# A change to a kernel

A Trainium2 kernel in Tile for eight cores. Each change is traced through the code before it is run; then its result is given, and at the end why.

## The inputs

From the reference program:

~~~python
kernel_name = 'mk_perceiver_d1_seqx_r4_b1bd10'
~~~

The reference program's inputs, by name, type and shape, before any split over the cores:

~~~text
x: bfloat16 [32, 64, 256]
ctx_1024: bfloat16 [32, 1601, 256]
L0_xattn_ws_w: bfloat16 [256, 4096]
L0_xattn_sa_wq: bfloat16 [256, 256]
L0_xattn_sa_wk: bfloat16 [256, 256]
L0_xattn_sa_wv: bfloat16 [256, 256]
L0_xattn_qa_q: bfloat16 [64, 256]
L0_xattn_qa_wk: bfloat16 [256, 256]
L0_xattn_qa_wv: bfloat16 [256, 256]
L0_xattn_mn_w: bfloat16 [64, 256]
L0_xattn_hn_w: bfloat16 [64, 256]
L0_attn_Wq: bfloat16 [256, 256]
L0_attn_bq: bfloat16 [256]
L0_attn_Wk1: bfloat16 [256, 256]
L0_attn_bk1: bfloat16 [256]
L0_attn_Wk2: bfloat16 [256, 256]
L0_attn_bk2: bfloat16 [256]
L0_attn_Wv1: bfloat16 [256, 256]
L0_attn_bv1: bfloat16 [256]
L0_attn_Wv2: bfloat16 [256, 256]
L0_attn_bv2: bfloat16 [256]
L0_attn_g1: bfloat16 [16]
L0_attn_g2: bfloat16 [16]
L0_attn_g3: bfloat16 [16]
L0_attn_g4: bfloat16 [16]
L0_attn_ln_g: bfloat16 [256]
L0_attn_ln_b: bfloat16 [256]
L0_attn_Wo: bfloat16 [256, 256]
L0_attn_bo: bfloat16 [256]
L0_ffn_router_weight: bfloat16 [8, 256]
L0_ffn_router_bias: bfloat16 [8]
L0_ffn_gate_up_proj: bfloat16 [8, 1024, 256]
L0_ffn_gate_up_proj_bias: bfloat16 [8, 1024]
L0_ffn_down_proj: bfloat16 [8, 256, 512]
L0_ffn_down_proj_bias: bfloat16 [8, 256]
~~~

## The kernel

This version passes the check below.

~~~python
import math
from contextlib import ExitStack
import concourse.bass as bass
import concourse.tile as tile
from concourse import mybir
BF = mybir.dt.bfloat16
F32 = mybir.dt.float32
AF = mybir.ActivationFunctionType
OP = mybir.AluOpType
AX = mybir.AxisListType
ALL8 = ("core_a", "core_b", "hbm")
GROUPS = [list(range(8))]
PRE = "L0_attn_"
def input_shard_spec():
    spec = {
        "x": (ALL8, None, None),
        "ctx_1024": (ALL8, None, None),
        "L0_xattn_ws_w": (None, ALL8),
        "L0_ffn_gate_up_proj": (ALL8, None, None),
        "L0_ffn_down_proj": (ALL8, None, None),
    }
    for w in ("Wq", "Wk1", "Wv1", "Wk2", "Wv2", "Wo"):
        spec[PRE + w] = (ALL8, None)
    return spec
class Pinned:
    def __init__(self, tc, eng):
        self.tc, self.eng, self.on = tc, eng, True
    def __getattr__(self, name):
        f = getattr(self.eng, name)
        def call(*a, **k):
            r = f(*a, **k)
            return self.tc.keep_in_program_order(r) if self.on and hasattr(r, "ins") else r
        return call
def kernel(tc, ins, outs):
    nc = tc.nc
    out = outs[0]
    G, SP = nc.gpsimd, nc.sync
    PE, V, A = Pinned(tc, nc.tensor), Pinned(tc, nc.vector), Pinned(tc, nc.scalar)
    GP = Pinned(tc, nc.gpsimd)
    NE = 3072
    O_DN = 2048
    NW = 1024
    NA = 384
    CH = ((0, 104), (104, 97))
    with (
        tc.tile_pool(name="const", bufs=1) as cp,
        tc.tile_pool(name="work", bufs=2) as wp,
        tc.tile_pool(name="ps", bufs=2, space=bass.MemoryType.PSUM) as pm,
        tc.tile_pool(name="chain", bufs=2, space=bass.MemoryType.PSUM) as pc,
        tc.tile_pool(name="pacc", bufs=2, space=bass.MemoryType.PSUM) as pa,
        tc.tile_pool(name="tp", bufs=2, space=bass.MemoryType.PSUM) as pt_,
    ):
        def T(shape, dt, name):
            return cp.tile(shape, dt, name=name)
        ph1 = ExitStack()
        p1 = ph1.enter_context(tc.tile_pool(name="ph1", bufs=1))
        early = ExitStack()
        ep = early.enter_context(tc.tile_pool(name="early", bufs=1))
        def T1(shape, dt, name):
            return p1.tile(shape, dt, name=name)
        def TE(shape, dt, name):
            return ep.tile(shape, dt, name=name)
        def mmps(name):
            return pm.tile([128, 512], F32, name=name, tag="mm")
        def chps(name):
            return pc.tile([128, 512], F32, name=name, tag="ch")
        def chtp(name):
            return pc.tile([128, 1024], BF, name=name, tag="ch")
        def accps(name):
            return pa.tile([128, 512], F32, name=name, tag="acc")
        def tpps(name):
            return pt_.tile([128, 1024], BF, name=name, tag="tp")
        A.preload_act_table_set("exp_and_others")
        ws = TE([128, 2, 512], BF, "ws")
        wkq = TE([128, 2, 256], BF, "wkq")
        wvq = TE([128, 2, 256], BF, "wvq")
        qaq = TE([64, 256], BF, "qaq")
        ctxn0 = T1([104, 4, 2048], BF, "ctxn0")
        ctxn1 = T1([97, 4, 2048], BF, "ctxn1")
        ctx = ins["ctx_1024"]
        def ld_ctx(eng, b):
            eng.dma_start(ctxn0[:, b, :], ctx[b, 0:832, :].rearrange("(n r) d -> n (r d)", r=8))
            eng.dma_start(ctxn1[0:96, b, :], ctx[b, 832:1600, :].rearrange("(n r) d -> n (r d)", r=8))
        wa = TE([128, 256], BF, "wa")
        wb = TE([64, 256], BF, "wb")
        gun = T1([128, 8, 256], BF, "gun")
        dnn = T1([128, 2, 512], BF, "dnn")
        xt = T([128, 2, 256], BF, "xt")
        mnw = T([128, 256], BF, "mnw")
        hnw = T([128, 256], BF, "hnw")
        NB = 1024 + 256 + 8
        brow = T([128, NB], BF, "brow")
        prow = T([128, 128], BF, "prow")
        gcol = T([16, 4], BF, "gcol")
        rwn = T([8, 256], BF, "rwn")
        dbn = T([8, 256], BF, "dbn")
        SP.dma_start(qaq[:], ins["L0_xattn_qa_q"][:, :])
        SP.dma_start(wkq[:], ins["L0_xattn_qa_wk"][:, :].rearrange("(a p) m -> p a m", p=128))
        SP.dma_start(ws[:], ins["L0_xattn_ws_w"][:, :].rearrange("(a p) m -> p a m", p=128))
        ld_ctx(SP, 0)
        SP.dma_start(ctxn1[96:97, :, 0:256], ctx[:, 1600, :].unsqueeze(0))
        ident = T([128, 128], BF, "ident")
        GP.memset(ident[:], 1.0)
        GP.affine_select(out=ident[:], in_=ident[:], compare_op=OP.is_equal, fill=0.0, base=0, pattern=[[-1, 128]], channel_multiplier=1)
        for i, w in enumerate(("Wq", "Wk1", "Wv1", "Wk2")):
            GP.dma_start(wa[32 * i:32 * i + 32, :], ins[PRE + w][:, :])
        for i, w in enumerate(("Wv2", "Wo")):
            GP.dma_start(wb[32 * i:32 * i + 32, :], ins[PRE + w][:, :])
        V.memset(prow[:], 0.0)
        A.dma_start(wvq[:], ins["L0_xattn_qa_wv"][:, :].rearrange("(a p) m -> p a m", p=128))
        for i in range(4):
            SP.dma_start(gcol[:, i:i + 1], ins[PRE + "g%d" % (i + 1)][:].unsqueeze(1))
        A.dma_start(prow[0:64, :], ins["L0_ffn_gate_up_proj_bias"][:, :].rearrange("e (a p) -> (e a) p", p=128))
        for i, w in enumerate(("bq", "ln_g", "ln_b")):
            A.dma_start(prow[64 + 2 * i:66 + 2 * i, :], ins[PRE + w][:].rearrange("(a p) -> a p", p=128))
        A.dma_start(rwn[:], ins["L0_ffn_router_weight"][:, :])
        ld_ctx(SP, 1)
        SP.dma_start(xt[:], ins["x"][:, :, :].rearrange("(t b) n d -> (b n) t d", t=2))
        for h in range(2):
            SP.dma_start(mnw[64 * h:64 * h + 64, :], ins["L0_xattn_mn_w"][:, :])
            SP.dma_start(hnw[64 * h:64 * h + 64, :], ins["L0_xattn_hn_w"][:, :])
        V.memset(brow[:], 0.0)
        for i, w in enumerate(("bk1", "bv1", "bk2", "bv2", "bo")):
            SP.dma_start(brow[0:1, 256 * i:256 * i + 256], ins[PRE + w][:].unsqueeze(0))
        SP.dma_start(brow[0:1, 1280:1288], ins["L0_ffn_router_bias"][:].unsqueeze(0))
        SP.dma_start(dbn[:], ins["L0_ffn_down_proj_bias"][:, :])
        idbig = TE([128, 2, 256], BF, "idbig")
        idl = T([128, 2, 32], BF, "idl")
        CT = T1([128, 16, 4, 202], BF, "CT")
        e0 = T([128, 128], BF, "e0")
        bones = T([128, 128], F32, "bones")
        Pp = [T([128, 202], BF, "Pp%d" % t) for t in range(2)]
        mhalf = T([128, 1], F32, "mhalf")
        V.memset(idbig[:], 0.0)
        for h in range(2):
            GP.tensor_copy(idbig[:, h, 128 * h:128 * h + 128], ident[:])
        pid = nc.scalar.partition_id()
        A.copy(idl[:], idbig[:, :, bass.ds(pid * 32, 32)])
        def early_consts():
            V.memset(CT[:, 2:16, :, 200:201], 0.0)
            V.memset(bones[:], 0.0)
            for h in range(2):
                V.memset(bones[64 * h:64 * h + 64, 64 * h:64 * h + 64], 1.0 / 16384.0)
            for t in range(2):
                V.memset(Pp[t][:], 0.0)
            V.memset(mhalf[:], -0.5)
        evn = [0]
        def evac(dst, src):
            evn[0] += 1
            if evn[0] % 2:
                V.tensor_copy(dst, src)
            else:
                A.copy(dst, src)
        rhsR = TE([128, 2, 320], BF, "rhsR")
        qaqT = TE([128, 2, 64], BF, "qaqT")
        p = tpps("p_q")
        for h in range(2):
            PE.transpose(p[:, 64 * h:64 * h + 64], qaq[:, 128 * h:128 * h + 128], ident[0:64, 0:64])
        V.tensor_copy(qaqT[:], p[:, 0:128].rearrange("p (a b) -> p a b", a=2))
        p = mmps("p_qt")
        for m in range(2):
            for h in range(2):
                PE.matmul(p[:, 64 * m:64 * m + 64], wkq[:, h, 128 * m:128 * m + 128], qaqT[:, h, :], start=(h == 0), stop=(h == 1))
        V.tensor_copy(rhsR[:, :, 256:320], p[:, 0:128].rearrange("p (a b) -> p a b", a=2))
        gs = T1([128, 4, 64], BF, "gs")
        w2s = T1([128, NW], BF, "w2s")
        was = T1([128, NA], BF, "was")
        es = T1([128, NE], BF, "es")
        gall = T1([128, 8, 256], BF, "gall")
        w2all = T1([128, 8, NW], BF, "w2all")
        wat = T([128, 8, NA], BF, "wat")
        wall = T([128, 8, NE], BF, "wall")
        bc = ExitStack()
        cc = bc.enter_context(tc.collective(replica_groups=GROUPS, shared_outs=[gall[:], w2all[:], wat[:], wall[:]], sems=4))
        def bcast(i, dst, src):
            inc = cc.remote_dma_broadcast_einops(dst[:], src, remote_sem=cc.sems[i], repeat="R p f -> S p R f")
            if i < 3:
                tc.keep_in_program_order(cc.last_trigger)
            return lambda: cc.wait_inc(cc.sems[i], inc, acquire=[dst[:]])
        p = mmps("p_g")
        for ft in range(4):
            for m in range(2):
                PE.matmul(p[:, 64 * ft:64 * ft + 64], ws[:, m, 128 * ft:128 * ft + 128], rhsR[:, m, 256:320], start=(m == 0), stop=(m == 1))
        V.tensor_copy(gs[:], p[:, 0:256].rearrange("p (a b) -> p a b", a=4))
        wait_g = bcast(0, gall, gs[:].rearrange("p a b -> p (a b)"))
        ld_ctx(GP, 2)
        ld_ctx(GP, 3)
        E16 = T([16, 256], BF, "E16")
        GP.memset(E16[:], 1.0)
        GP.affine_select(out=E16[:], in_=E16[:], compare_op=OP.is_ge, fill=0.0, base=0, pattern=[[1, 256]], channel_multiplier=-16)
        GP.affine_select(out=E16[:], in_=E16[:], compare_op=OP.is_ge, fill=0.0, base=15, pattern=[[-1, 256]], channel_multiplier=16)
        p = tpps("p_wv")
        for m in range(2):
            for h in range(2):
                PE.transpose(p[:, (2 * m + h) * 128:(2 * m + h + 1) * 128], wvq[:, h, 128 * m:128 * m + 128], ident[:])
        evac(rhsR[:, :, 0:256], p[:, 0:512].rearrange("p (a b) -> p a b", a=2))
        for f2 in range(2):
            p = mmps("p_w2")
            for ft in (2 * f2, 2 * f2 + 1):
                for m in range(2):
                    PE.matmul(p[:, 256 * (ft % 2):256 * (ft % 2) + 256], ws[:, m, 128 * ft:128 * ft + 128], rhsR[:, m, 0:256], start=(m == 0), stop=(m == 1))
            evac(w2s[:, 512 * f2:512 * f2 + 512], p[:])
        wait_w2 = bcast(1, w2all, w2s[:])
        def prep_wa():
            p = tpps("p_wa")
            pv = p[:, 0:384].rearrange("p (c w i) -> p c w i", c=2, w=6)
            for ch in range(2):
                PE.transpose(p[:, 192 * ch:192 * ch + 128], wa[:, 128 * ch:128 * ch + 128], ident[:])
                PE.transpose(p[:, 192 * ch + 128:192 * ch + 192], wb[:, 128 * ch:128 * ch + 128], ident[0:64, 0:64])
            esw = was[:].rearrange("p (c w i) -> p c w i", c=2, w=6)
            V.tensor_tensor(out=esw[:, :, 0:5, :], in0=pv[:, :, 0:5, :], in1=idl[:].unsqueeze(2).to_broadcast([128, 2, 5, 32]), op=OP.add)
            V.tensor_copy(esw[:, :, 5, :], pv[:, :, 5, :])
            return bcast(2, wat, was[:])
        waits = []
        def prep_expert():
            for dh in range(2):
                yield
                p = tpps("p_gu")
                for j in range(8):
                    PE.transpose(p[:, 128 * j:128 * j + 128], gun[:, j, 128 * dh:128 * dh + 128], ident[:])
                evac(es[:, 1024 * dh:1024 * dh + 1024], p[:])
            yield
            p = tpps("p_dn")
            for it in range(4):
                for dt in range(2):
                    PE.transpose(p[:, it * 256 + dt * 128:it * 256 + dt * 128 + 128], dnn[:, dt, 128 * it:128 * it + 128], ident[:])
            evac(es[:, O_DN:O_DN + 1024], p[:])
            waits.append(bcast(3, wall, es[:]))
        def ctx_T(b, ks=(0, 4, 8, 12)):
            for k0 in ks:
                yield
                p = tpps("p_ct")
                pv = p[:, 0:808].rearrange("p (k n) -> p k n", k=4)
                for kk in range(4):
                    k = k0 + kk
                    L = 97 if k < 2 else 96
                    PE.transpose(pv[:, kk, 0:104], ctxn0[:, b, 128 * k:128 * k + 128], ident[0:104, 0:104])
                    PE.transpose(pv[:, kk, 104:104 + L], ctxn1[0:L, b, 128 * k:128 * k + 128], ident[0:L, 0:L])
                if k0 == 0:
                    evac(CT[:, 0:2, b, 0:201], pv[:, 0:2, 0:201])
                    evac(CT[:, 2:4, b, 0:200], pv[:, 2:4, 0:200])
                else:
                    evac(CT[:, k0:k0 + 4, b, 0:200], pv[:, :, 0:200])
        def w2tile(k, ab):
            return 4 * ab + k // 4, k % 4
        PT = [T([104, 2, 2, 2, 64], BF, "PT%d" % t) for t in range(2)]
        def scores(t, sc):
            for k in range(16):
                if k % 4 == 0:
                    yield
                for ab in range(2):
                    R, ft = w2tile(k, ab)
                    for j in range(2):
                        PE.matmul(sc[64 * j:64 * j + 64, 0:200], gall[:, R, ft * 64:ft * 64 + 64],
                                  CT[:, k, 2 * t + j, ab:ab + 200], start=(k == 0 and ab == 0), stop=(k == 15 and ab == 1))
        def softmax(t, sc):
            mx = wp.tile([128, 1], F32, name="mx")
            V.tensor_reduce(out=mx[:], in_=sc[:, 0:200], axis=AX.X, op=OP.max)
            nb = wp.tile([128, 1], F32, name="nb")
            V.tensor_scalar(out=nb[:], in0=mx[:], scalar1=-1.0 / 16, scalar2=None, op0=OP.mult)
            pe = wp.tile([128, 200], F32, name="pe")
            sm = wp.tile([128, 1], F32, name="sm")
            A.activation(pe[:], sc[:, 0:200], AF.Exp, bias=nb[:], scale=1.0 / 16, accum_out=sm[:])
            V.reciprocal(sm[:], sm[:])
            V.tensor_scalar(out=Pp[t][:, 1:201], in0=pe[:], scalar1=sm[:], scalar2=None, op0=OP.mult)
        def probs_T(t):
            p = tpps("p_pt")
            for c, (m0, L) in enumerate(CH):
                for ab in range(2):
                    PE.transpose(p[0:L, (2 * c + ab) * 128:(2 * c + ab + 1) * 128], Pp[t][:, m0 + 1 - ab:m0 + 1 - ab + L], ident[:])
            for c, (m0, L) in enumerate(CH):
                for j in range(2):
                    evac(PT[t][0:L, c, j, :, :], p[0:L, 256 * c:256 * c + 256].rearrange("p (a j q) -> p j a q", a=2, j=2)[:, j])
        xln = T([128, 2, 256], F32, "xln")
        def rsig(dst, src, eps):
            l = wp.tile([128, 1], F32, name="lnt")
            V.tensor_scalar(out=l[:], in0=src, scalar1=eps, scalar2=None, op0=OP.add)
            G.tensor_tensor(out=dst, in0=l[:], in1=mhalf[:], op=OP.pow)
        def lnorm(dst, src):
            st = wp.tile([128, 6], F32, name="st")
            V.bn_stats(out=st[:], in_=src)
            mv = wp.tile([128, 2], F32, name="mv")
            V.bn_aggr(out=mv[:], in_=st[:])
            rs = wp.tile([128, 1], F32, name="rs")
            rsig(rs[:], mv[:, 1:2], 1e-05)
            V.tensor_scalar(out=dst, in0=src, scalar1=mv[:, 0:1], scalar2=rs[:], op0=OP.subtract, op1=OP.mult)
        x1 = T([128, 2, 256], F32, "x1")
        def memory(t, mem):
            PWT = pwp.tile([128, 16, 2, 2, 64], BF, name="PWT")
            for k0 in range(0, 16, 2):
                p = mmps("pw") if t == 0 or k0 % 4 == 0 else pt_.tile([128, 512], F32, name="pw2", tag="tp")
                for kk in range(2):
                    k = k0 + kk
                    for j in range(2):
                        b = 2 * t + j
                        for c, (m0, L) in enumerate(CH):
                            if c == 1 and k >= 2:
                                L = 96
                            src = ctxn0 if c == 0 else ctxn1
                            o = (2 * kk + j) * 128
                            PE.matmul(p[:, o:o + 128], src[0:L, b, 128 * k:128 * k + 128],
                                      PT[t][0:L, c, j, :, :].rearrange("p a q -> p (a q)"), start=(c == 0), stop=(c == 1))
                pv = p[:].rearrange("p (k j a q) -> p k a j q", k=2, j=2, a=2)
                yield
                for kk in range(2):
                    evac(PWT[:, k0 + kk], pv[:, kk])
                for kk in range(2):
                    k = k0 + kk
                    for ab in range(2):
                        R, ft = w2tile(k, ab)
                        PE.matmul(mem[:, 0:256], PWT[:, k, ab].rearrange("p j q -> p (j q)"),
                                  w2all[:, R, ft * 256:ft * 256 + 256], start=(k == 0 and ab == 0), stop=(k == 15 and ab == 1))
        def rms_rstd(mem, col, ss):
            PE.matmul(mem[:, col:col + 1], bones[:], ss, start=True, stop=True)
            r = wp.tile([128, 1], F32, name="rr")
            rsig(r[:], mem[:, col:col + 1], 1.1920929e-07)
            return r
        def post_mem(t, mem):
            junk = wp.tile([128, 256], BF, name="junk")
            ss = wp.tile([128, 1], F32, name="ss")
            A.activation(junk[:], mem[:, 0:256], AF.Square, accum_out=ss[:])
            r = rms_rstd(mem, 256, ss[:])
            yield
            h = wp.tile([128, 256], F32, name="h")
            V.scalar_tensor_tensor(out=h[:], in0=mem[:, 0:256], scalar=r[:], in1=mnw[:], op0=OP.mult, op1=OP.mult)
            V.tensor_tensor(out=h[:], in0=h[:], in1=xln[:, t, :], op=OP.add)
            junk = wp.tile([128, 256], BF, name="junk")
            ss = wp.tile([128, 1], F32, name="ss2")
            A.activation(junk[:], h[:], AF.Square, accum_out=ss[:])
            yield
            hw = wp.tile([128, 256], F32, name="hw", bufs=1)
            V.tensor_tensor(out=hw[:], in0=h[:], in1=hnw[:], op=OP.mult)
            r = rms_rstd(mem, 257, ss[:])
            yield
            V.scalar_tensor_tensor(out=x1[:, t, :], in0=hw[:], scalar=r[:], in1=xt[:, t, :], op0=OP.mult, op1=OP.add)
        pcols = T([128, 70], F32, "pcols")
        bu1 = T([128, 32], F32, "bu1")
        bg1 = T([128, 32], F32, "bg1")
        gE = T([16, 2, 256], BF, "gE")
        gcf = T([16, 4], F32, "gcf")
        o16 = T([16, 128], BF, "o16")
        g13 = T([128, 512], BF, "g13")
        bo1 = T([128, 128], BF, "bo1")
        gp = T([128, 2, 4], F32, "gp")
        bqg = T([128, 2], F32, "bqg")
        mask4 = T([128, 512], BF, "mask4")
        rwT = T([128, 2, 8], BF, "rwT")
        def consts_g2():
            GP.memset(e0[:], 0.0)
            GP.memset(e0[0:1, :], 1.0)
            GP.memset(bo1[:], 0.0)
            for h in range(2):
                GP.memset(bo1[64 * h:64 * h + 64, 64 * h:64 * h + 64], 1.0)
        def consts_v():
            V.memset(o16[:], 1.0 / 64)
            V.tensor_copy(gcf[:], gcol[:])
            for i in range(2):
                V.tensor_scalar(out=gE[:, i, :], in0=E16[:], scalar1=gcf[:, 2 * i:2 * i + 1], scalar2=None, op0=OP.mult)
        def consts_p():
            p = tpps("p_pr")
            PE.transpose(p[:, 0:128], prow[:], ident[:])
            for dh in range(2):
                PE.transpose(p[:, 128 + 8 * dh:136 + 8 * dh], rwn[:, 128 * dh:128 * dh + 128], ident[0:8, 0:8])
            p2 = chps("p_og")
            for i in range(2):
                PE.matmul(p2[:, 256 * i:256 * i + 256], o16[:], gE[:, i, :], start=True, stop=True)
            p3 = chps("p_gp")
            for ch in range(2):
                PE.matmul(p3[:, 4 * ch:4 * ch + 4], E16[:, 128 * ch:128 * ch + 128], gcol[:], start=True, stop=True)
            PE.matmul(p3[:, 128:256], E16[:, 0:128], E16[:, 0:128], start=True, stop=True)
            V.tensor_copy(pcols[:], p[:, 0:70])
            V.tensor_copy(rwT[:], p[:, 128:144].rearrange("p (a b) -> p a b", a=2))
            return p2, p3
        def consts_e(p2, p3):
            V.tensor_scalar(out=bu1[:], in0=pcols[:, 0:64].rearrange("p (e u i) -> p e u i", e=8, u=2)[:, :, 1, :],
                            scalar1=1.0, scalar2=None, op0=OP.add)
            V.tensor_scalar(out=bg1[:], in0=pcols[:, 0:64].rearrange("p (e u i) -> p e u i", e=8, u=2)[:, :, 0, :],
                            scalar1=1.702, scalar2=None, op0=OP.mult)
            V.tensor_copy(g13[:], p2[:])
            V.tensor_copy(gp[:], p3[:, 0:8].rearrange("p (a b) -> p a b", a=2))
            for ch in range(2):
                V.tensor_scalar(out=bqg[:, ch:ch + 1], in0=pcols[:, 64 + ch:65 + ch], scalar1=gp[:, ch, 3:4], scalar2=gp[:, ch, 1:2], op0=OP.mult, op1=OP.add)
            for i in range(4):
                V.tensor_scalar(out=mask4[:, 128 * i:128 * i + 128], in0=p3[:, 128:256], scalar1=1.0 / 64, scalar2=None, op0=OP.mult)
        def W(w, ch):
            o = ch * 192 + w * 32
            return wat[:, :, o:o + 32]
        wqT = T([128, 2, 256], BF, "wqT")
        def mk_wq():
            for ch in range(2):
                G.tensor_copy(wqT[:, ch, :].rearrange("p (r i) -> p r i", r=8), W(0, ch))
        x2 = T([128, 2, 256], F32, "x2")
        hnT = T([128, 2, 256], BF, "hnT")
        acc = T([128, 2, 256], F32, "acc")
        cw = T([128, 2, 8], F32, "cw")
        def to_T(src, name, sc=None):
            p = chtp("p_t")
            for ch in range(2):
                PE.transpose(p[:, 128 * ch:128 * ch + 128], src[:, 128 * ch:128 * ch + 128], ident[:])
            return p
        def attn(t):
            xn = wp.tile([128, 256], BF, name="xn")
            yield
            lnorm(xn[:], x1[:, t, :])
            yield
            p = to_T(xn, "p_xn")
            yield
            xnT = wp.tile([128, 2, 128], BF, name="xnT")
            evac(xnT[:], p[:, 0:256].rearrange("p (a b) -> p a b", a=2))
            yield
            kv = wp.tile([128, 4, 256], BF, name="kv")
            for half in range(2):
                p = chps("p_kv")
                PE.matmul(p[:], e0[:], brow[:, 512 * half:512 * half + 512], start=True, stop=False)
                for ch in range(2):
                    o = ch * 192 + (1 + 2 * half) * 32
                    PE.matmul(p[:].rearrange("p (w r i) -> p r w i", w=2, r=8), xnT[:, ch, :],
                              wat[:, :, o:o + 64].rearrange("p r (w i) -> p r w i", w=2), start=False, stop=(ch == 1))
                yield
                ev = V.tensor_copy if half == 0 else A.copy
                ev(kv[:, 2 * half:2 * half + 2, :], p[:].rearrange("p (a b) -> p a b", a=2))
            yield
            sms, p12s = [], []
            for j in range(2):
                p = chps("p_s")
                r = slice(64 * j, 64 * j + 64)
                for i in range(2):
                    for ch in range(2):
                        c = slice(128 * ch, 128 * ch + 128)
                        PE.matmul(p[:, 256 * i + 128 * ch:256 * i + 128 * ch + 128], kv[r, 2 * i, c], kv[r, 2 * i + 1, c], start=True, stop=True)
                yield
                sm = wp.tile([128, 512], BF, name="smk")
                V.tensor_tensor(out=sm[:], in0=p[:], in1=mask4[:], op=OP.mult)
                p12 = wp.tile([128, 256], BF, name="p12")
                G.tensor_tensor(out=p12[:], in0=sm[:, 0:256], in1=sm[:, 256:512], op=OP.mult)
                sms.append(sm)
                p12s.append(p12)
            yield
            qT = wp.tile([128, 2, 128], BF, name="qT")
            qg = wp.tile([128, 2, 128], BF, name="qg")
            p = chps("p_qT")
            for oh in range(2):
                for ch in range(2):
                    PE.matmul(p[:, 128 * oh:128 * oh + 128], wqT[:, ch, 128 * oh:128 * oh + 128], xnT[:, ch, :], start=(ch == 0), stop=(ch == 1))
            for oh in range(2):
                A.activation(qT[:, oh, :], p[:, 128 * oh:128 * oh + 128], AF.Identity, bias=pcols[:, 64 + oh:65 + oh])
            for oh in range(2):
                A.activation(qg[:, oh, :], p[:, 128 * oh:128 * oh + 128], AF.Identity, bias=bqg[:, oh:oh + 1], scale=gp[:, oh, 3:4])
            yield
            p = chps("p_uv")
            for i in range(2):
                PE.matmul(p[:, 256 * i:256 * i + 256], bo1[:], kv[:, 3 - 2 * i, :], start=True, stop=True)
            uv = wp.tile([128, 512], BF, name="uvk")
            V.tensor_tensor(out=uv[:], in0=p[:], in1=g13[:], op=OP.mult)
            yield
            p = chps("p_o")
            for ch in range(2):
                for j in range(2):
                    q = slice(64 * j, 64 * j + 64)
                    PE.matmul(p[q, :].rearrange("p (i c e) -> p i c e", i=2, c=2)[:, :, ch, :], qT[:, ch, q],
                              sms[j][:].rearrange("p (i c e) -> p i c e", i=2, c=2)[:, :, ch, :], start=True, stop=True)
            yield
            y = wp.tile([128, 512], BF, name="abk")
            V.tensor_tensor(out=y[:], in0=p[:], in1=uv[:], op=OP.mult)
            y13 = wp.tile([128, 256], BF, name="y13")
            V.tensor_tensor(out=y13[:], in0=y[:, 0:256], in1=y[:, 256:512], op=OP.add)
            yield
            p = chps("p_o4")
            for ch in range(2):
                c = slice(128 * ch, 128 * ch + 128)
                for j in range(2):
                    q = slice(64 * j, 64 * j + 64)
                    PE.matmul(p[q, c], qg[:, ch, q], p12s[j][:, c], start=True, stop=True)
            ao = wp.tile([128, 256], F32, name="ao")
            V.tensor_tensor(out=ao[:], in0=p[:, 0:256], in1=y13[:], op=OP.add)
            n = wp.tile([128, 256], BF, name="xn")
            yield
            lnorm(n[:], ao[:])
            yield
            p = to_T(n, "p_n")
            nT = wp.tile([128, 2, 128], BF, name="xnT")
            V.tensor_scalar(out=nT[:, 0, :], in0=p[:, 0:128], scalar1=pcols[:, 66:67], scalar2=pcols[:, 68:69], op0=OP.mult, op1=OP.add)
            A.activation(nT[:, 1, :], p[:, 128:256], AF.Identity, bias=pcols[:, 69:70], scale=pcols[:, 67:68])
            p = chps("p_o2")
            PE.matmul(p[:, 0:256], e0[:], brow[:, 1024:1280], start=True, stop=False)
            for ch in range(2):
                PE.matmul(p[:, 0:256], nT[:, ch, :], W(5, ch), start=False, stop=(ch == 1))
            yield
            V.tensor_tensor(out=x2[:, t, :], in0=p[:, 0:256], in1=x1[:, t, :], op=OP.add)
            hn = wp.tile([128, 256], BF, name="xn")
            yield
            lnorm(hn[:], x2[:, t, :])
            yield
            p = to_T(hn, "p_hn")
            yield
            evac(hnT[:, :, 128 * t:128 * t + 128], p[:, 0:256].rearrange("p (a b) -> p a b", a=2))
        def router(t):
            yield
            p = chps("p_r")
            PE.matmul(p[:, 0:8], e0[:], brow[:, 1280:1288], start=True, stop=False)
            for dh in range(2):
                PE.matmul(p[:, 0:8], hnT[:, dh, 128 * t:128 * t + 128], rwT[:, dh, :], start=False, stop=(dh == 1))
            yield
            lg = wp.tile([128, 8], F32, name="lg")
            V.tensor_copy(lg[:], p[:, 0:8])
            m8 = wp.tile([128, 8], F32, name="m8")
            V.max(out=m8[:], in_=lg[:])
            nm = wp.tile([128, 1], F32, name="nm")
            V.tensor_scalar(out=nm[:], in0=m8[:, 0:1], scalar1=-0.5, scalar2=None, op0=OP.mult)
            ex = wp.tile([128, 8], F32, name="ex")
            yield
            th = wp.tile([128, 8], F32, name="th")
            A.activation(th[:], lg[:], AF.Tanh, bias=nm[:], scale=0.5)
            V.tensor_scalar(out=ex[:], in0=th[:], scalar1=-1.0, scalar2=1.0, op0=OP.mult, op1=OP.add)
            yield
            V.reciprocal(ex[:], ex[:])
            V.scalar_tensor_tensor(out=ex[:], in0=th[:], scalar=1.0, in1=ex[:], op0=OP.add, op1=OP.mult)
            yield
            su = wp.tile([128, 1], F32, name="su")
            V.scalar_tensor_tensor(out=ex[:], in0=lg[:], scalar=m8[:, 3:4], in1=ex[:], op0=OP.is_ge, op1=OP.mult, accum_out=su[:])
            V.reciprocal(su[:], su[:])
            cb = wp.tile([128, 8], BF, name="cb")
            V.tensor_scalar(out=cb[:], in0=ex[:], scalar1=su[:], scalar2=None, op0=OP.mult)
            V.tensor_scalar(out=cw[:, t, :], in0=ex[:], scalar1=su[:], scalar2=1.0 / 1.702, op0=OP.mult, op1=OP.mult)
            yield
            p = chtp("p_c")
            PE.transpose(p[0:8, 0:128], cb[:], ident[:])
            cT = wp.tile([8, 128], BF, name="cT")
            V.tensor_copy(cT[:], p[0:8, 0:128])
            yield
            p = chps("p_db")
            PE.matmul(p[:, 0:256], cT[:], dbn[:], start=True, stop=True)
            yield
            V.tensor_tensor(out=acc[:, t, :], in0=p[:, 0:256], in1=x2[:, t, :], op=OP.add)
        yo = T([128, 512], BF, "yo")
        SMAX = 1.702 * 7.0 / (1.0 + math.exp(-1.702 * 7.0))
        def ffn_up(e, t, hs):
            s = fp.tile([128, 512], BF, name="fs")
            u = fp.tile([128, 512], BF, name="fu")
            for g in range(2):
                yield
                p = mmps("p_gt") if g == 0 else pt_.tile([128, 512], F32, name="p_up", tag="tp")
                for it in range(4):
                    for dh in range(2):
                        o = dh * 1024 + g * 512 + it * 128
                        PE.matmul(p[:, 128 * it:128 * it + 128], wall[:, e, o:o + 128], hnT[:, dh, 128 * t:128 * t + 128], start=(dh == 0), stop=(dh == 1))
                if g == 0:
                    for it in range(4):
                        c = 4 * e + it
                        f = slice(128 * it, 128 * it + 128)
                        A.activation(s[:, f], p[:, f], AF.Silu, bias=bg1[:, c:c + 1], scale=1.702)
                else:
                    V.tensor_tensor(out=u[:].rearrange("p (a b) -> p a b", a=4), in0=p[:].rearrange("p (a b) -> p a b", a=4),
                                    in1=bu1[:, 4 * e:4 * e + 4].unsqueeze(2).to_broadcast([128, 4, 128]), op=OP.add)
            V.tensor_scalar(out=u[:], in0=u[:], scalar1=8.0, scalar2=-6.0, op0=OP.min, op1=OP.max)
            V.tensor_scalar(out=s[:], in0=s[:], scalar1=SMAX, scalar2=None, op0=OP.min)
            h = fp.tile([128, 512], BF, name="fh")
            G.tensor_tensor(out=h[:], in0=s[:], in1=u[:], op=OP.mult)
            hs.append((e, t, h))
        def ffn_down(e, t, s):
            p = accps("p_dnp")
            for it in range(4):
                PE.matmul(p[:, 0:256], s[:, 128 * it:128 * it + 128], wall[:, e, O_DN + 256 * it:O_DN + 256 * it + 256],
                          start=(it == 0), stop=(it == 3))
            dst = yo[:, 256 * t:256 * t + 256] if e == 7 else acc[:, t, :]
            V.scalar_tensor_tensor(out=dst, in0=p[:, 0:256], scalar=cw[:, t, e:e + 1], in1=acc[:, t, :], op0=OP.mult, op1=OP.add)
        wait_wa = prep_wa()
        GP.dma_start(gun[:], ins["L0_ffn_gate_up_proj"][0].rearrange("(a p) m -> p a m", p=128))
        GP.dma_start(dnn[:], ins["L0_ffn_down_proj"][0].rearrange("(a p) m -> p a m", p=128))
        def run(*gens):
            for g in gens:
                if g is not None:
                    for _ in g:
                        pass
        def seq(*gens):
            for g in gens:
                if g is not None:
                    yield
                    yield from g
        def weave(main, fill, n, m):
            while True:
                for _ in range(n):
                    if next(main, END) is END:
                        return
                for _ in range(m):
                    next(fill, END)
        END = object()
        def as_gen(f, *a):
            f(*a)
            return
            yield
        run(ctx_T(0))
        early_consts()
        consts_g2()
        consts_v()
        cst = consts_p()
        run(ctx_T(1))
        wait_g()
        sc0 = accps("sc")
        run(scores(0, sc0))
        consts_e(*cst)
        softmax(0, sc0)
        run(ctx_T(2, (0, 4)))
        probs_T(0)
        lnorm(xln[:, 0, :], xt[:, 0, :])
        lnorm(xln[:, 1, :], xt[:, 1, :])
        wait_w2()
        PE.on = V.on = A.on = False
        early.close()
        pwp = ph1.enter_context(tc.tile_pool(name="pwp", bufs=1, reuse_waits="tile"))
        mem0 = accps("mem")
        sc1 = accps("sc")
        fill = seq(ctx_T(2, (8, 12)), prep_expert(), ctx_T(3), scores(1, sc1), as_gen(softmax, 1, sc1), as_gen(probs_T, 1))
        weave(memory(0, mem0), fill, 1, 1)
        wait_wa()
        mk_wq()
        chain0 = seq(post_mem(0, mem0), attn(0), router(0))
        weave(fill, chain0, 1, 1)
        mem1 = accps("mem")
        weave(memory(1, mem1), chain0, 1, 2)
        run(chain0)
        ph1.close()
        ph2 = ExitStack()
        fp = ph2.enter_context(tc.tile_pool(name="ffn", bufs=4, reuse_waits="tile"))
        waits[0]()
        bc.close()
        yall = [fp.tile([128, 8, 256], BF, name="yall%d" % t, bufs=1) for t in range(2)]
        ov = out[:, :, :].rearrange("(r t b) n d -> (b n) r t d", r=8, t=2)
        with tc.collective(replica_groups=GROUPS, shared_outs=[y[:] for y in yall], sems=2) as cc:
            def send(t):
                inc = cc.remote_dma_broadcast_einops(yall[t][:], yo[:, 256 * t:256 * t + 256], remote_sem=cc.sems[t], repeat="R p f -> S p R f")
                cc.wait_inc(cc.sems[t], inc, acquire=[yall[t][:]])
                SP.dma_start(ov[:, :, t], yall[t][:])
            def ffn(t):
                prev = []
                for e in range(8):
                    yield from ffn_up(e, t, prev)
                    if len(prev) > 2:
                        yield
                        ffn_down(*prev.pop(0))
                for q in prev:
                    yield
                    ffn_down(*q)
            chain1 = seq(post_mem(1, mem1), attn(1), router(1))
            ffn0 = ffn(0)
            weave(chain1, ffn0, 2, 1)
            run(ffn0)
            send(0)
            run(ffn(1))
            send(1)
        ph2.close()
~~~

## The check

Each version is built for the chip and then run in the instruction-level simulator with its race detector on. The run must end, and the outputs must be finite and agree with the reference within bounds. A version can fail by a data race, a semaphore race, a deadlock, NaN or inf, wrong values, a read of memory that it has not written, or a refusal by the build. The simulator fills memory that was never written with NaN and refuses most reads of bytes that still belong to an earlier tile. Tile gives a tile its slot at its first write; tiles of one tag take their slots in the order in which the code first writes them, while other ready work may be reordered; a deadlock over slots is found when the kernel is built.

## Change 1, to the kernel above

~~~diff
--- before.py
+++ after.py
@@ -71,6 +71,15 @@
         def tpps(name):
             return pt_.tile([128, 1024], BF, name=name, tag="tp")
         A.preload_act_table_set("exp_and_others")
+        wz = cp.tile([128, 512], BF, name="wz")
+        V.memset(wz[:], 0.0)
+        wps = [None]
+        def warm(n):
+            if wps[0] is None:
+                wps[0] = accps("warm")
+            for _ in range(n):
+                PE.matmul(wps[0][:], wz[:, 0:128], wz[:], start=True, stop=True)
+        warm(4)
         ws = TE([128, 2, 512], BF, "ws")
         wkq = TE([128, 2, 256], BF, "wkq")
         wvq = TE([128, 2, 256], BF, "wvq")
@@ -157,6 +166,7 @@
         for h in range(2):
             PE.transpose(p[:, 64 * h:64 * h + 64], qaq[:, 128 * h:128 * h + 128], ident[0:64, 0:64])
         V.tensor_copy(qaqT[:], p[:, 0:128].rearrange("p (a b) -> p a b", a=2))
+        warm(2)
         p = mmps("p_qt")
         for m in range(2):
             for h in range(2):
@@ -177,6 +187,7 @@
             if i < 3:
                 tc.keep_in_program_order(cc.last_trigger)
             return lambda: cc.wait_inc(cc.sems[i], inc, acquire=[dst[:]])
+        warm(2)
         p = mmps("p_g")
         for ft in range(4):
             for m in range(2):
@@ -194,6 +205,7 @@
             for h in range(2):
                 PE.transpose(p[:, (2 * m + h) * 128:(2 * m + h + 1) * 128], wvq[:, h, 128 * m:128 * m + 128], ident[:])
         evac(rhsR[:, :, 0:256], p[:, 0:512].rearrange("p (a b) -> p a b", a=2))
+        warm(2)
         for f2 in range(2):
             p = mmps("p_w2")
             for ft in (2 * f2, 2 * f2 + 1):
@@ -303,7 +315,10 @@
                 pv = p[:].rearrange("p (k j a q) -> p k a j q", k=2, j=2, a=2)
                 yield
                 for kk in range(2):
-                    evac(PWT[:, k0 + kk], pv[:, kk])
+                    if kk == 1 or (t == 1 and k0 % 4 == 2):
+                        A.copy(PWT[:, k0 + kk], pv[:, kk])
+                    else:
+                        V.tensor_copy(PWT[:, k0 + kk], pv[:, kk])
                 for kk in range(2):
                     k = k0 + kk
                     for ab in range(2):
@@ -417,8 +432,8 @@
                     PE.matmul(p[:].rearrange("p (w r i) -> p r w i", w=2, r=8), xnT[:, ch, :],
                               wat[:, :, o:o + 64].rearrange("p r (w i) -> p r w i", w=2), start=False, stop=(ch == 1))
                 yield
-                ev = V.tensor_copy if half == 0 else A.copy
-                ev(kv[:, 2 * half:2 * half + 2, :], p[:].rearrange("p (a b) -> p a b", a=2))
+                V.tensor_copy(kv[:, 2 * half, :], p[:, 0:256])
+                A.copy(kv[:, 2 * half + 1, :], p[:, 256:512])
             yield
             sms, p12s = [], []
             for j in range(2):
@@ -549,13 +564,19 @@
                         c = 4 * e + it
                         f = slice(128 * it, 128 * it + 128)
                         A.activation(s[:, f], p[:, f], AF.Silu, bias=bg1[:, c:c + 1], scale=1.702)
+                elif t == 0 and e % 2 == 0:
+                    for it in range(4):
+                        c = 4 * e + it
+                        f = slice(128 * it, 128 * it + 128)
+                        A.activation(u[:, f], p[:, f], AF.Identity, bias=bu1[:, c:c + 1])
                 else:
                     V.tensor_tensor(out=u[:].rearrange("p (a b) -> p a b", a=4), in0=p[:].rearrange("p (a b) -> p a b", a=4),
                                     in1=bu1[:, 4 * e:4 * e + 4].unsqueeze(2).to_broadcast([128, 4, 128]), op=OP.add)
             V.tensor_scalar(out=u[:], in0=u[:], scalar1=8.0, scalar2=-6.0, op0=OP.min, op1=OP.max)
             V.tensor_scalar(out=s[:], in0=s[:], scalar1=SMAX, scalar2=None, op0=OP.min)
             h = fp.tile([128, 512], BF, name="fh")
-            G.tensor_tensor(out=h[:], in0=s[:], in1=u[:], op=OP.mult)
+            for f in (slice(0, 256), slice(256, 512)):
+                G.tensor_tensor(out=h[:, f], in0=s[:, f], in1=u[:, f], op=OP.mult)
             hs.append((e, t, h))
         def ffn_down(e, t, s):
             p = accps("p_dnp")
@@ -589,12 +610,16 @@
             f(*a)
             return
             yield
+        warm(2)
         run(ctx_T(0))
         early_consts()
+        warm(3)
         consts_g2()
         consts_v()
         cst = consts_p()
+        warm(2)
         run(ctx_T(1))
+        wps[0] = None
         wait_g()
         sc0 = accps("sc")
         run(scores(0, sc0))
~~~

### Trace

1. The hunks in order.
 a. `wz` is added: a [128, 512] bf16 const tile, zeroed by pinned `V.memset`. `warm(n)` issues n matmuls into one PSUM tile from `accps("warm")` (tag "acc", bufs=2), and `warm(4)` is called at once.
 b. `warm(2)` is added before `p_qt`, before `p_g` and before `p_w2`.
 c. In `memory`, the evacuation of `pv[:, kk]` into `PWT` gets a fixed engine instead of `evac`.
 d. In `attn`, the `kv` evacuation of one chain bank is split by columns: V takes 0:256, A takes 256:512.
 e. In `ffn_up`, for t == 0 and even e, `u` comes from four `A.activation` Identity calls with bias `bu1[:, c:c+1]`.
 f. The `h` product on GpSimd is split into two halves.
 g. `warm(2)`, `warm(3)` and `warm(2)` are added around `ctx_T(0)`, `early_consts` and `consts_p`; then `wps[0] = None`.

2. Is `wz` written before use, and is the matmul legal? `V.memset(wz[:], 0.0)` covers all 512 columns of 128 partitions. The matmul reads `wz[:, 0:128]` as stationary and `wz[:]` as moving: K=128, M=128, N=512, fp32 out of 2048 bytes, exactly one bank. The moving limit is 128x512. `accps` and `PE` are both defined above the first call. Bytes and shapes are in order.

3. Does `wz` still fit in SBUF? The growth is 1024 bytes, but the pools are large, so the sum is made with 32-byte padding.
 Const, old: x and norm rows plus `brow` (2592) to `dbn` 5952; `ident`, `idl`, `e0`, `bones` bring 7104; `Pp` and `mhalf` 7968; `wat` 14112; `wall` 63264; `E16` and `PT` 65824; `xln`, `x1` 69920; `pcols` through `rwT` 74176; `wqT`, `x2`, `hnT`, `acc`, `cw`, `yo` 81408. With `wz`: 82432.
 Work: large tags 11808 plus 17 small tags at 32 is 12352, twice 24704, plus `hw` 1024 gives 25728.
 ph1: `ctxn0`/`ctxn1` 32768, `gun` 4096, `dnn` 2048, `CT` 25856, `gs` 512, `w2s` 2048, `was` 768, `es` 6144, `gall` 4096, `w2all` 16384: 94720.
 Early: 2048+1024+1024+512+512+512+1024+1280+256 = 8192; `PWT` afterwards is 16*2*2*64*2 = 8192 as well.
 Total 82432+25728+94720+8192 = 211072. The Trainium skill's SBUF page gives about 208 KiB usable, 212992. The margin is about 1,800 bytes, so it fits. Phase 2 replaces 102912 bytes with 12288+8192, far smaller.

4. Can the long-lived `warm` tile starve the "acc" tag? First writes in code order: warm, sc0, mem0, sc1, mem1, then the `p_dnp` tiles. Warm takes slot 0 and sc0 slot 1. No other "acc" tile is written while warm is alive: the last `warm(2)` precedes `run(ctx_T(1))`, and sc0's first write comes in `scores(0, sc0)` after it. mem0 needs slot 0, whose accessors are warm matmuls only, all pinned earlier on PE. sc1 needs slot 1, free once `softmax(0, sc0)` has read it, and that softmax stands before `memory(0, mem0)`. mem1 needs mem0's slot, whose last reader is in `post_mem(0)`; chain0 starts with that generator and is drawn by `weave(fill, chain0, 1, 1)` before mem1 is written. No circular wait arises. Pool banks stay 2+2+2+2 = 8.

5. Do the pinned warm matmuls close a cycle on the queue? On PE, `warm(4)` waits only for the memset, the first pinned V instruction in the code. The later warms read only `wz` and write only their own bank, so each is immediately ready at its place. Repeated writes to one bank come from one engine, and the tensor-engine page states that matmuls start and complete in program order with the same full array tile. Nobody reads the warm result; `start=True` each time also means no accumulation on old data. mem0 later begins with start=True in that bank and `sc0` lives in the other one, so stale contents or bits are not consumed.

6. Hunk c by hand. For t=0, k0=0: kk=0 goes to V, kk=1 to A. For t=1, k0=2: both go to A. For k0=14, t=1: 14 % 4 is 2, both A. Every `PWT[:, k0+kk]` is still written once, with the same views, before the two matmul reads. Could V and A collide in the PSUM bank? Tile orders any same-bank pair of different engines within a tensor. `evn` now advances less, so later `evac` calls may change engine: `xnT`, `hnT`, `CT`, `es`, `PT`. Both engines can read PSUM and write bf16 to SBUF, so only timing moves.

7. Hunk d. The output view `"p (w r i) -> p r w i"` puts w=0 in columns 0:256 and w=1 in 256:512. The old copy placed those in `kv[:, 2*half]` and `kv[:, 2*half+1]`; the new lines write the same. Half 0 fills 0 and 1, half 1 fills 2 and 3, before `p_s` and `p_uv` read them. The two reads share a bank across engines and are serialized as in step 6.

8. Hunk e. For e=0, it=0..3: c=0..3; for e=6, it=3: c=27. The old broadcast `bu1[:, 4*e:4*e+4].unsqueeze(2)` adds column 4e+it to block it, the same value. `bu1` is fp32 [128, 32], written by `consts_e` long before. Is Identity computable while Silu's table is active? The activation page says the cheap functions appear in every set and that a load is placed before any activation needing one. Scale defaults to 1, so the result is x plus bias in fp32, rounded to bf16 as before. All four blocks are written before the V clamp reads `u[:]`.

9. Hunk f. Slices 0:256 and 256:512 cover `h`; both operands are in SBUF, legal for GpSimd, each partition stays on its own core, and `ffn_down` reads the tile with dependencies on both writes. `fh` keeps its four slots and first-write order.

10. Weighing: no access is left unordered, no value changes beyond rounding, and no slot cycle exists. The riskiest newcomer is the PSUM tile held across setup in "acc"; it is closed by its last matmul preceding `scores(0, sc0)` with two slots available. The SBUF margin is thin, about 1,800 bytes by the printed shapes. The forecast is a pass.

Verdict before the run: it passes the check (chance of passing: 88 in 100).

### Result

The version passed the check.

## Why change 1 passed

A near version deadlocked:

~~~text
concourse.bass_interp.DeadlockException: Deadlock detected!
Tile p_gp_367 (needed by I-368, InstMatmult from kernel.py::31) is waiting for a slot of tag 'ch' of pool 'chain' (bufs=2); all of that tag's slots are held by p_og_364, warm_121.
If the tiles on a line above must be live at the same time, raise bufs= for their tag or give some of them another tag.
Core 0, ins I-369, InstMatmult from kernel.py::31 deadlocked waiting for instruction I-368, InstMatmult from kernel.py::31 to start in instruction I-369
Core 0, ins I-370, InstMatmult from kernel.py::31 deadlocked waiting for instruction I-368, InstMatmult from kernel.py::31 to start in instruction I-370
~~~

From that version to this one:

~~~diff
--- before.py
+++ after.py
@@ -77,5 +77,5 @@
         def warm(n):
             if wps[0] is None:
-                wps[0] = chps("warm")
+                wps[0] = accps("warm")
             for _ in range(n):
                 PE.matmul(wps[0][:], wz[:, 0:128], wz[:], start=True, stop=True)
~~~

The change could most easily have broken at the PSUM slot that `warm` holds through the setup. Its tile is allocated once and written by every `warm(n)` up to the last `warm(2)` before `run(ctx_T(1))`, so its slot cannot be released until then.

In the passing version `wps[0] = accps("warm")` puts it under tag "acc" (bufs=2). The next "acc" tile first written is `sc0`, in `scores(0, sc0)`, after the last warm matmul, and a second slot is free anyway. Nothing that a warm matmul stands behind on the tensor queue needs the held slot.

The near version used `chps("warm")`, tag "ch", also bufs=2. There `consts_p` writes two more tiles of that tag, `p2` ("p_og") and `p3` ("p_gp"), both live until `consts_e`. The message names exactly this: `p_gp_367` waits for a slot of 'ch', both held by `p_og_364` and `warm_121`. `warm` cannot be released before the `warm(2)` after `consts_p`, and the pinned tensor queue puts that behind the blocked p_gp matmul; `p_og` is read only in `consts_e`, after `scores`. The deciding rule, two slots per tag held until the last accessor, comes from the code's `bufs=2` and the message.

The trace in hindsight. Step 4 decided it, with step 5 on the pinned queue: it listed the first writes of tag "acc" and placed the last warm matmul before `sc0`.

Step 3 calls phase 2 "12288+8192", and a recount agrees: `fp` tiles `fs`, `fu`, `fh` take 3 × 1024 × 4 = 12288 and `yall` 2 × 4096 = 8192, so those numbers hold. Its total of 211072 also recounts from the printed shapes; the build shows only that the tiles fit.

Step 5 is false in "the first pinned V instruction in the code" only if an earlier V call existed; none is printed, so it stands.

Step 6 has one false point: it says that later `evac` calls may change engine because `evn` advances less. `memory` made its two `evac` calls one after the other with no yield between them, so `evn` loses an even number each time, its parity at every other call is unchanged, and `xnT`, `hnT`, `CT`, `es` and `PT` keep their engines. The forecast did not rest on it. The pass settles the doubts over SBUF space and the slots of "acc"; the chip was not run.

To carry over. When a PSUM tile is kept alive across a stretch of pinned code, list every other tile of its tag first written in that stretch and count how many must be live together against `bufs`.
